# A change to a kernel

A Trainium2 kernel in raw Bass. Each change is traced through the code before it is run; then its result is given, and at the end why.

## The inputs

From the reference program:

~~~python
kernel_name = 'mk_perceiver_d1_seqx_r4_c2b384'
~~~

The reference program's inputs, by name, type and shape:

~~~text
x: float32 [32, 32, 256]
ctx_1024: float32 [32, 257, 256]
L0_xattn_Wq: float32 [256, 256]
L0_xattn_bq: float32 [256]
L0_xattn_Wk: float32 [256, 256]
L0_xattn_bk: float32 [256]
L0_xattn_Wv: float32 [256, 256]
L0_xattn_bv: float32 [256]
L0_attn_Wq: float32 [256, 1024]
L0_attn_Wk: float32 [256, 1024]
L0_attn_Wv: float32 [256, 1024]
L0_attn_Wo: float32 [1024, 256]
L0_attn_W_feat: float32 [64, 128]
L0_ffn_w1: float32 [1024, 256]
L0_ffn_w2: float32 [256, 1024]
~~~

## The kernel

This version passes the check below. Parts that the changes do not touch are left out, as marked.

~~~python
from contextlib import ExitStack
import concourse.bass as bass
import numpy as np
from concourse import mybir
F32 = mybir.dt.float32
F32R = mybir.dt.float32r
BF16 = mybir.dt.bfloat16
ALU = mybir.AluOpType
ACT = mybir.ActivationFunctionType
AX = mybir.AxisListType
P = 128
B, T, D = 32, 32, 256
L = 257
NG = B * T // P
BG = P // T
PT = 2 * T
DC = D // P
H, HD, NF = 16, 64, 128
E = H * HD
HALF_E = E // 2
PAIRS = H // 2
STEPS = 2 * PAIRS
HALF = NG // 2
TOK = HALF * P
VW = HD + 1
HID = 4 * D
HC = HID // P
LN_EPS, DEN_EPS, Q_EPS = 1e-5, 1e-6, 1e-5
# ... lines 29 to 35 stand in the diff
        def bank(name, shape, dt=F32):
            return stack.enter_context(nc.psum_tensor(name, shape, dt))
        base = (nc.sbuf_base + 63) // 64 * 64
        size = {F32: 4, F32R: 4, BF16: 2}
# ... lines 40 to 42 left out
            def take(self, name, shape, dt=F32):
                t = nc.alloc_sbuf_tensor_at(name, shape, dt, offset=self.at)
                self.at += (int(np.prod(shape[1:])) * size[dt] + 31) // 32 * 32
                return t
        keep = Region(base)
        res = keep.take("res", [P, NG, D])
        nT_hi = keep.take("nT_hi", [P, DC, NG * P], F32R)
        nT_lo = keep.take("nT_lo", [P, DC, NG * P], F32R)
        wp_raw = keep.take("wp_raw", [P, 2, DC, P])
        w1q = keep.take("w1q", [P, DC, HID], BF16)
        w2q = keep.take("w2q", [P, HC, D], BF16)
        ident = keep.take("ident", [P, P])
        identb = keep.take("identb", [P, P], BF16)
# ... lines 56 to 60 left out
        ones = keep.take("ones", [P, P])
        wp_hi = keep.take("wp_hi", [P, 2, DC, P], F32R)
        wp_lo = keep.take("wp_lo", [P, 2, DC, P], F32R)
        mh = keep.take("mh", [P, NG])
        lnm = keep.take("lnm", [P, 3, NG, 2])
        lnv = keep.take("lnv", [P, 3, NG])
        lnr = keep.take("lnr", [P, 3, NG])
        lns = keep.take("lns", [P, 3, NG, 6])
        sm = keep.take("sm", [P, 8, NG])
        wsum = keep.take("wsum", [P, 8])
# ... lines 71 to 73 left out
        bqk = keep.take("bqk", [P, 4, DC])
# ... lines 75 to 79 left out
        wv_hi = keep_v.take("wv_hi", [P, DC, E], F32R)
        wv_lo = keep_v.take("wv_lo", [P, DC, E], F32R)
# ... lines 82 to 90 left out
        z2 = Region(work_at)
        x_hi = [[z2.take(f"x_hi{h}{t}", [P, TOK], F32R) for t in range(2)] for h in range(2)]
        x_lo = [[z2.take(f"x_lo{h}{t}", [P, TOK], F32R) for t in range(2)] for h in range(2)]
        sq_hi = [[z2.take(f"sq_hi{h}{t}", [P, TOK], F32R) for t in range(2)] for h in range(2)]
        sq_lo = [[z2.take(f"sq_lo{h}{t}", [P, TOK], F32R) for t in range(2)] for h in range(2)]
        sq = [[z2.take(f"sq{h}{t}", [P, TOK]) for t in range(2)] for h in range(2)]
        w1_raw = z2.take("w1_raw", [P, DC, HID])
        w2_raw = z2.take("w2_raw", [P, HC, D])
        smk = [z2.take(f"smk{h}", [P, 2 * HALF, PT]) for h in range(2)]
        z = Region(work_at)
        wv_raw = z.take("wv_raw", [P, DC, E])
        xwq = z.take("xwq", [P, DC, D])
        xwk = z.take("xwk", [P, DC, D])
        xwv = z.take("xwv", [P, DC, D])
# ... lines 105 to 112 stand in the diff
        xT_lo = z.take("xT_lo", [P, DC, TOK], F32R)
        qkT = [z.take(f"qkT{i}", [P, DC, TOK]) for i in range(2)]
# ... lines 115 to 125 stand in the diff
        xr3 = z3.take("xr3", [P, D])
        aq = z3.take("aq", [P, D], BF16)
# ... lines 128 to 134 left out
        assert top <= nc.sbuf_usable_end, (top, nc.sbuf_usable_end)
        b0, b1, b2, b3 = (bank(f"b{i}", [P, 512]) for i in range(4))
# ... lines 137 to 155 stand in the diff
        ln_var = [sem(f"ln_var{i}") for i in range(3)]
        ln_rstd = [sem(f"ln_rstd{i}") for i in range(3)]
        ln_out = [sem(f"ln_out{i}") for i in range(3)]
        t_sum = sem("t_sum")
        xT_mm, xT_h, xT_l = sem("xT_mm"), sem("xT_h"), sem("xT_l")
        qk_mm, qk_cp = sem("qk_mm"), sem("qk_cp")
        sc_mm, sc_bias, sc_exp = sem("sc_mm"), sem("sc_bias"), sem("sc_exp")
        pT_mm, pT_cp = sem("pT_mm"), sem("pT_cp")
        av_mm, av_cp, avT_mm, avT_h, avT_l = (sem(n) for n in ("av_mm", "av_cp", "avT_mm", "avT_h", "avT_l"))
        wv_mm, x1_cp = sem("wv_mm"), sem("x1_cp")
        nT_mm, nT_h, nT_l = sem("nT_mm"), sem("nT_h"), sem("nT_l")
        v_mm, v_cp = sem("v_mm"), sem("v_cp")
        w_split = sem("w_split")
        a_mm = sem("a_mm")
        x_h, x_l = sem("x_h"), sem("x_l")
        sq_f, sq_h, sq_l = sem("sq_f"), sem("sq_h"), sem("sq_l")
# ... lines 172 to 181 left out
        def _(sp):
            def load_ctx(g):
                if g >= CB:
                    sp.wait_ge(sc_mm, g - CB + 1)
                sp.dma_start(cT[g % CB][:], ctxT[:, BG * g:BG * (g + 1), :].rearrange(
                    "(c p) b k -> p c b k", p=P)).then_inc(ld_cT[g % CB], 16)
                if g >= CB:
                    sp.wait_ge(av_mm, g - CB + 1)
                sp.dma_start(cn[g % CB][:], ctx[BG * g:BG * (g + 1), 0:2 * P, :].rearrange(
                    "b (p c) d -> p b c d", c=2)).then_inc(ld_cn[g % CB], 16)
            def load_pair(p):
# ... lines 193 to 218 stand in the diff
                load_ctx(g)
            sp.wait_ge(av_cp, NG)
            sp.dma_start(w1_raw[:], w1T.rearrange("(c p) n -> p c n", p=P)).then_inc(ld_w1, 16)
            sp.dma_start(w2_raw[:], w2T.rearrange("(c p) n -> p c n", p=P)).then_inc(ld_w2, 16)
            sp.dma_start(wo[:], aWo.rearrange("(c p) n -> p c n", p=P)).then_inc(ld_wo, 16)
# ... lines 224 to 227 left out
            for g in range(NG):
                sp.wait_ge(fin_r, g + 1)
                sp.dma_start(outv[g], fin[g % 2][:]).then_inc(stored[g % 2], 16)
            for s in stored:
                sp.wait_ge(s, 16 * NG // 2)
        @block.gpsimd
# ... lines 234 to 264 stand in the diff
                pool.wait_ge(ld_qk, p * 32 + 32)
                ones_c = ones[:].rearrange("p (c n) -> p c n", c=1).broadcast_to([P, DC, P])
                for t in range(2):
                    nc.gpsimd.tensor_tensor(wp_hi[:, t], wp_raw[:, t], ones_c, ALU.mult).then_inc(w_split, 1)
                for t in range(2):
                    pool.wait_ge(w_split, p * 4 + 1 + t)
# ... lines 271 to 282 stand in the diff
                    pool.wait_ge(sq_f, 2 * s + t + 1)
                    pool.wait_ge(sq_h, 2 * s + t + 1)
# ... lines 285 to 317 left out
                    round_a(i)
        @block.scalar
# ... lines 320 to 338 stand in the diff
                    act.wait_ge(pT_mm, g - 1)
                    act.wait_ge(av_cp, g - 1)
                nc.scalar.activation(prob[g % 2][:, 0:L], b1[:, 0:L], ACT.Exp, bias=sm[:, 2, g:g + 1],
                                     accum_out=sm[:, 3, g:g + 1]).then_inc(sc_exp, 1)
            def pTc(g):
                act.wait_ge(pT_mm, g + 1)
                if g >= 1:
                    act.wait_ge(av_mm, g)
                copy(pT[:], b3[:, 0:2 * P]).then_inc(pT_cp, 1)
            def avT(g):
# ... lines 349 to 358 stand in the diff
                    act.wait_ge(setup_pool, 2)
                copy(va[:, g, hh * 8:hh * 8 + 8, 0:HD], (b2[:], b6)[hh].rearrange("p (h d) -> p h d", d=HD)
                     ).then_inc(v_cp, 1)
            def weight_sum(n, raw, junk_out, load):
                act.wait_ge(load, 16)
                nc.scalar.activation(junk_out, raw, ACT.Abs, accum_out=wsum[:, n:n + 1]).then_inc(w_sum, 1)
            def squares(s):
                for t in range(2):
                    act.wait_ge(a_mm, s * 2 + 1 + t)
# ... lines 368 to 405 stand in the diff
                for t in range(2):
                    for a in range(2):
                        act.wait_ge(f_mm, 4 * s + 2 * t + a + 1)
                        nc.scalar.activation(phi[s % 2][t][a][:], (b2, b3)[a][:], ACT.Exp).then_inc(f_exp, 1)
            for i in range(1, STEPS + 1):
# ... lines 411 to 416 stand in the diff
                    act.wait_ge(o_mm, g - 1)
                copy(yT[g % 2][:, 0:4, :], b0[:]).then_inc(yT_a, 1)
# ... lines 419 to 461 left out
        def _(dve):
            count = [0]
            def link(ins):
                count[0] += 1
                ins.then_inc(dve_step, 1)
                dve.wait_ge(dve_step, count[0])
# ... lines 468 to 472 left out
            def stats(n, g0, g1):
                for g in range(g0, g1):
                    mark(nc.vector.bn_stats(lns[:, n, g, :], res[:, g, :]))
                settle()
                for g in range(g0, g1):
                    mark(nc.vector.bn_aggr(lnm[:, n, g, :], lns[:, n, g, :]))
                settle()
# ... lines 480 to 540 stand in the diff
                link(nc.vector.tensor_reduce(sm[:, 0, g:g + 1], b1[:, 0:L], AX.X, ALU.max))
                link(nc.vector.tensor_tensor(sm[:, 1, g:g + 1], sm[:, 0, g:g + 1], sm[:, 5, g:g + 1], ALU.add))
                nc.vector.tensor_tensor(sm[:, 2, g:g + 1], sm[:, 5, g:g + 1], sm[:, 1, g:g + 1],
                                        ALU.subtract).then_inc(sc_bias, 1)
            def avc(g):
                dve.wait_ge(av_mm, g + 1)
                if g >= 1:
                    dve.wait_ge(avT_mm, g)
                if g == 0:
                    dve.wait_ge(ld_cl, 16 * BG)
                nc.vector.scalar_tensor_tensor(out=av[:], in0=cl[:, g, :], scalar=prob[g % 2][:, L - 1:L],
# ... lines 552 to 567 stand in the diff
                mark(nc.vector.reciprocal(sm[:, 4, g:g + 1], sm[:, 3, g:g + 1]))
            def weight_scales():
                dve.wait_ge(w_bc, 1)
# ... lines 571 to 573 left out
                for at, half in ((4, 0.5), (6, -0.5)):
                    nc.vector.tensor_scalar(wsum[:, at:at + 2], wsum[:, 2:4], half, None, ALU.mult).then_inc(w_half, 1)
            def copies(s):
                for t in range(2):
# ... lines 578 to 616 stand in the diff
                    dve.wait_ge(n_mm, s - 1)
                nc.vector.tensor_tensor(
                    smk[s % 2][:], b45[:, s % 2, :].rearrange("p (g n) -> p g n", n=PT),
                    mask[:].rearrange("p (a n) -> p a n", a=1).broadcast_to([P, 2 * HALF, PT]),
                    ALU.mult).then_inc(s_mask, 1)
            def outputs(s):
# ... lines 623 to 630 left out
                for a in range(2):
                    nc.vector.tensor_tensor(
                        y[:, HALF * h:HALF * (h + 1), pair * P + a * HD:pair * P + (a + 1) * HD], acc[:, a, :, 0:HD],
                        rden[:, h, HALF * a:HALF * (a + 1)].rearrange("p (g o) -> p g o", o=1).broadcast_to([P, HALF, HD]),
                        ALU.mult).then_inc(n_y, 1)
# ... lines 636 to 642 stand in the diff
                if i >= 3:
                    outputs(i - 3)
# ... lines 645 to 697 left out
        def _(pe):
            def three(acc, l_hi, l_lo, r_hi, r_lo, first, last):
# ... lines 700 to 745 stand in the diff
                for c in range(DC):
                    for b in range(BG):
                        at = (g % HALF) * P + T * b
                        mm = pe.matmul(b1[T * b:T * (b + 1), 0:L], qkT[g // HALF][:, c, at:at + T],
                                       cT[g % CB][:, c, b, :], start=(c == 0), stop=(c == DC - 1))
                mm.then_inc(sc_mm, 1)
            def pTt(g):
                pe.wait_ge(sc_exp, g + 1)
                if g >= 1:
                    pe.wait_ge(pT_cp, g)
                for c in range(2):
                    mm = pe.transpose(b3[:, c * P:(c + 1) * P], prob[g % 2][:, c:2 * P:2], ident[:])
                mm.then_inc(pT_mm, 1)
            def avm(g):
                pe.wait_ge(pT_cp, g + 1)
                pe.wait_ge(ld_cn[g % CB], 16 * (g // CB + 1))
                if g >= 1:
                    pe.wait_ge(av_cp, g)
                for c in range(2):
                    for b in range(BG):
                        mm = pe.matmul(b4[T * b:T * (b + 1), 0:D], pT[:, c, T * b:T * (b + 1)],
                                       cn[g % CB][:, b, c, :], start=(c == 0), stop=(c == 1))
# ... lines 768 to 784 stand in the diff
                    mm = three(b0[:, 0:D], avT_hi[:, c, :], avT_lo[:, c, :], xwv_hi[:, c, :], xwv_lo[:, c, :],
                               c == 0, c == DC - 1)
                mm.then_inc(wv_mm, 1)
            def nT(g):
                pe.wait_ge(ln_out[1], g + 1)
# ... lines 790 to 802 stand in the diff
                    mm = three((b2[:], b6)[hh], nT_hi[:, c, g * P:(g + 1) * P], nT_lo[:, c, g * P:(g + 1) * P],
# ... lines 804 to 845 stand in the diff
                pe.wait_ge(sq_l, 2 * s + t + 1)
                terms = ((feat_hi, x_hi[h][t]), (feat_lo, x_hi[h][t]), (feat_hi, x_lo[h][t]),
                         (neg_half, sq_hi[h][t]), (neg_half, sq_lo[h][t]))
                for n, (w, v) in enumerate(terms):
                    for a in range(2):
                        if n == 0 and 4 * s + 2 * t + a >= 2:
                            pe.wait_ge(f_exp, 4 * s + 2 * t + a - 1)
                        rows = slice(HD * a, HD * (a + 1))
# ... lines 854 to 856 left out
            def attention(s):
# ... lines 858 to 861 left out
                for a in range(2):
                    for g in range(HALF):
                        for b in range(P // PT):
                            at = slice(g * P + b * PT, g * P + (b + 1) * PT)
# ... lines 866 to 868 left out
            def numerators(s):
# ... lines 870 to 873 left out
                for g in range(HALF):
                    for b, a in ((0, 0), (1, 1), (0, 1), (1, 0)):
                        keys = slice(PT * b, PT * (b + 1))
# ... lines 877 to 887 stand in the diff
            for i in range(2, STEPS):
                if i % 2 == 0:
                    pe.wait_ge(w_split, 2 * i + 4)
# ... lines 891 to 896 stand in the diff
                attention(i - 2)
# ... lines 898 to 973 left out
def kernel(**inputs):
# ... lines 975 to 977 left out
    ctx = a["ctx_1024"]
    rows = np.arange(P)
    key, query = rows[:, None] % PT, np.arange(PT)[None, :]
    causal = (key <= query) & (key // T == query // T)
    data = {
        "x": a["x"].reshape(B * T, D), "ctx": ctx, "ctxT": ctx.transpose(2, 0, 1),
        "xWq": a["L0_xattn_Wq"], "bq": a["L0_xattn_bq"].reshape(DC, P).T, "xWk": a["L0_xattn_Wk"], "bk": a["L0_xattn_bk"].reshape(DC, P).T,
        "xWvT": a["L0_xattn_Wv"].T, "bv": a["L0_xattn_bv"],
        "aWq": a["L0_attn_Wq"], "aWk": a["L0_attn_Wk"], "aWv": a["L0_attn_Wv"], "aWo": a["L0_attn_Wo"],
# ... lines 987 to 992 stand in the diff
    for name, v in data.items():
        v = np.ascontiguousarray(v)
# ... lines 995 to 1000 left out
~~~

## The check

Each version is built for the chip and then run in the instruction-level simulator with its race detector on. The run must end, and the outputs must be finite and agree with the reference within bounds. A version can fail by a data race, a semaphore race, a deadlock, NaN or inf, wrong values, a read of memory that it has not written, or a refusal by the build. The simulator fills memory that was never written with NaN and refuses most reads of bytes that still belong to an earlier tile.

## Change 1, to the kernel above

~~~diff
--- before.py
+++ after.py
@@ -29,7 +29,7 @@
 ROUND = 12582912.0
 CB = 3
 def build(nc, x, ctx, ctxT, xWq, bq, xWk, bk, xWvT, bv, aWq, aWk, aWv, aWo, Wf, w1T, w2T,
-          ident_d, mask_d, out):
+          ident_d, mask_d, seq_d, out):
     with ExitStack() as stack:
         def sem(name):
             return stack.enter_context(nc.semaphore(name))
@@ -105,8 +105,6 @@
         bvb = z.take("bvb", [P, D])
         m_hi = z.take("m_hi", [P, DC, D], F32R)
         m_lo = z.take("m_lo", [P, DC, D], F32R)
-        xwv_hi = z.take("xwv_hi", [P, DC, D], F32R)
-        xwv_lo = z.take("xwv_lo", [P, DC, D], F32R)
         v1b = z.take("v1b", [P, D + 2])
         xn = z.take("xn", [P, HALF, D])
         xT_hi = z.take("xT_hi", [P, DC, TOK], F32R)
@@ -115,11 +113,14 @@
         prob = [z.take(f"prob{i}", [P, L + 3]) for i in range(2)]
         pT = z.take("pT", [P, 2, P])
         cl = z.take("cl", [P, NG, D])
+        z.at = max(z.at, z2.at - 2 * size[F32] * 2 * HALF * PT)
+        xn2 = [z.take(f"xn2_{i}", [P, D]) for i in range(2)]
         z.at = max(z.at, z2.at)
+        xwv_hi = z.take("xwv_hi", [P, DC, D], F32R)
+        xwv_lo = z.take("xwv_lo", [P, DC, D], F32R)
         av = z.take("av", [P, D])
         avT_hi = z.take("avT_hi", [P, DC, P], F32R)
         avT_lo = z.take("avT_lo", [P, DC, P], F32R)
-        xn2 = [z.take(f"xn2_{i}", [P, D]) for i in range(2)]
         z3 = Region(work_at)
         yT = [z3.take(f"yT{i}", [P, HC, P]) for i in range(2)]
         xn3 = z3.take("xn3", [P, D])
@@ -137,19 +138,23 @@
         b45 = bank("b45", [P, 2, 512])
         b67 = bank("b67", [P, 2, 512])
         b4, b5, b6, b7 = b45[:, 0, :], b45[:, 1, :], b67[:, 0, :], b67[:, 1, :]
-        def xT_bank(g):
-            return b7 if g in (1, 3) else b6
-        def qk_bank(h, c):
-            return ((b0, b2), (b2, b6))[h][c][:, :]
-        ld_x = [sem(f"ld_x{i}") for i in range(2)]
-        ld_c, ld_small, ld_wv, ld_xwv, ld_w1, ld_w2, ld_qk, ld_wo, ld_cl = (
-            sem(n) for n in ("ld_consts", "ld_small", "ld_wv", "ld_xwv", "ld_w1", "ld_w2",
+        def qk_bank(j, m):
+            return (b7, b6)[m][:, 0:D] if j < 2 else b7[:, m * D:(m + 1) * D]
+        def proj_bank(s, t):
+            return (b5, b7)[t] if s == 0 else (b0, b1)[t][:]
+        ld_x = [sem(f"ld_x{i}") for i in range(3)]
+        ld_m, ld_bq, ld_bk, ld_ident, ld_bv = (sem(n) for n in ("ld_m", "ld_bq", "ld_bk", "ld_ident", "ld_bv"))
+        ld_c, ld_wv, ld_xwv, ld_w1, ld_w2, ld_qk, ld_wo, ld_cl = (
+            sem(n) for n in ("ld_consts", "ld_wv", "ld_xwv", "ld_w1", "ld_w2",
                              "ld_qk", "ld_wo", "ld_cl"))
         ld_cT = [sem(f"ld_cT{i}") for i in range(CB)]
         ld_cn = [sem(f"ld_cn{i}") for i in range(CB)]
         stored = [sem(f"stored{i}") for i in range(2)]
         dve_step = sem("dve_step")
-        setup_mm, setup_cp, setup_pool, setup_dve = (sem(n) for n in ("setup_mm", "setup_cp", "setup_pool", "setup_dve"))
+        setup_pool, setup_dve = sem("setup_pool"), sem("setup_dve")
+        m_mm, m_h, m_l = sem("m_mm"), sem("m_h"), sem("m_l")
+        u_mm, u_cp, v1_mm, v1_cp, id_cp = (sem(n) for n in ("u_mm", "u_cp", "v1_mm", "v1_cp", "id_cp"))
+        res_b = sem("res_b")
         wv_h, wv_l = sem("wv_h"), sem("wv_l")
         split1, w_sum, w_bc, w_scale, w_half, w_low, w_quant = (
             sem(n) for n in ("split1", "w_sum", "w_bc", "w_scale", "w_half", "w_low", "w_quant"))
@@ -193,26 +198,19 @@
                 for t, w in enumerate((aWq, aWk)):
                     sp.dma_start(wp_raw[:, t], w.rearrange("(c p) n -> p c n", p=P)[:, :, p * P:(p + 1) * P]
                                  ).then_inc(ld_qk, 16)
-            for h in range(2):
-                sp.dma_start(res[:, HALF * h:HALF * (h + 1), :], x.rearrange("(g p) d -> p g d", p=P)[
-                    :, HALF * h:HALF * (h + 1), :]).then_inc(ld_x[h], 16)
-            sp.dma_start(xwq[:], xWq.rearrange("(c p) d -> p c d", p=P)).then_inc(ld_small, 16)
-            sp.dma_start(xwk[:], xWk.rearrange("(c p) d -> p c d", p=P)).then_inc(ld_small, 16)
-            sp.dma_start(bqk[:, 0, :], bq).then_inc(ld_small, 16)
-            sp.dma_start(bqk[:, 1, :], bk).then_inc(ld_small, 16)
-            sp.dma_start(ident[:], ident_d).then_inc(ld_c, 16)
+            def load_x(n, g0, g1):
+                sp.dma_start(res[:, g0:g1, :], x.rearrange("(g p) d -> p g d", p=P)[:, g0:g1, :]).then_inc(ld_x[n], 16)
+            load_x(0, 0, 2)
+            sp.dma_start(xwk[:], xWk.rearrange("(c p) d -> p c d", p=P)).then_inc(ld_m, 16)
+            load_x(1, 2, 4)
+            load_ctx(0)
+            load_x(2, 4, NG)
+            load_ctx(1)
+            sp.dma_start(wv_raw[:], aWv.rearrange("(c p) n -> p c n", p=P)).then_inc(ld_wv, 16)
+            load_ctx(2)
             sp.dma_start(mask[:], mask_d).then_inc(ld_c, 16)
             sp.dma_start(feat[0:HD, :], Wf).then_inc(ld_c, 16)
             sp.dma_start(feat[HD:P, :], Wf).then_inc(ld_c, 16)
-            load_ctx(0)
-            for b in range(BG):
-                sp.dma_start(cl[T * b:T * (b + 1), :, :], ctx[:, 2 * P, :].rearrange(
-                    "(g b) d -> b g d", b=BG)[b:b + 1].broadcast_to([T, NG, D])).then_inc(ld_cl, 16)
-            sp.dma_start(xwv[:], xWvT.rearrange("(c p) d -> p c d", p=P)).then_inc(ld_xwv, 16)
-            sp.dma_start(bvb[:], bv.rearrange("(a d) -> a d", a=1).broadcast_to([P, D])).then_inc(ld_xwv, 16)
-            load_ctx(1)
-            load_ctx(2)
-            sp.dma_start(wv_raw[:], aWv.rearrange("(c p) n -> p c n", p=P)).then_inc(ld_wv, 16)
             for g in range(3, NG):
                 if g == NG - 2:
                     load_pair(0)
@@ -234,31 +232,38 @@
         def _(pool):
             nc.gpsimd.memset(ones[:], 1.0).then_inc(setup_pool, 1)
             nc.gpsimd.memset(va[:, :, :, HD:VW], 1.0).then_inc(setup_pool, 1)
-            pool.wait_ge(setup_dve, 1)
-            for h in range(2):
-                pool.wait_ge(ln_var[0], h + 1)
-                nc.gpsimd.tensor_tensor(lnr[:, 0, HALF * h:HALF * (h + 1)], lnv[:, 0, HALF * h:HALF * (h + 1)],
-                                        mh[:, 0:HALF], ALU.pow).then_inc(ln_rstd[0], 1)
+            def x_rstd(j):
+                pool.wait_ge(ln_var[0], j + 1)
+                nc.gpsimd.tensor_tensor(lnr[:, 0, 2 * j:2 * j + 2], lnv[:, 0, 2 * j:2 * j + 2],
+                                        mh[:, 0:2], ALU.pow).then_inc(ln_rstd[0], 1)
             def add_bias(g):
                 pool.wait_ge(ln_out[0], g + 1)
                 if g == 0:
-                    pool.wait_ge(ld_xwv, 32)
-                nc.gpsimd.tensor_tensor(res[:, g, :], res[:, g, :], bvb[:], ALU.add).then_inc(setup_pool, 1)
+                    pool.wait_ge(ld_bv, 16)
+                nc.gpsimd.tensor_tensor(res[:, g, :], res[:, g, :], bvb[:], ALU.add).then_inc(res_b, 1)
             def rstd(n, g):
                 pool.wait_ge(ln_var[n], g + 1)
                 nc.gpsimd.tensor_tensor(lnr[:, n, g:g + 1], lnv[:, n, g:g + 1], mh[:, 0:1],
                                         ALU.pow).then_inc(ln_rstd[n], 1)
-            add_bias(0)
-            pool.wait_ge(ld_xwv, 32)
+            def x2_norm(g):
+                pool.wait_ge(ln_rstd[1], g + 1)
+                if g >= 2:
+                    pool.wait_ge(nT_mm, g - 1)
+                nc.gpsimd.tensor_scalar(xn2[g % 2][:], res[:, g, :], lnm[:, 1, g, 0:1], lnr[:, 1, g:g + 1],
+                                        ALU.subtract, ALU.mult).then_inc(ln_out[1], 1)
+            pool.wait_ge(setup_dve, 1)
+            x_rstd(0)
+            x_rstd(1)
+            pool.wait_ge(ln_out[0], 4)
+            pool.wait_ge(ld_xwv, 16)
             nc.gpsimd.tensor_copy(xwv_hi[:], xwv[:]).then_inc(split1, 1)
             pool.wait_ge(split1, 1)
-            nc.gpsimd.tensor_tensor(xwv_lo[:], xwv[:], xwv_hi[:].bitcast(F32), ALU.subtract).then_inc(split1, 1)
-            add_bias(1)
-            def split_wv(hh):
-                pool.wait_ge(wv_h, hh + 1)
-                cols = slice(HALF_E * hh, HALF_E * (hh + 1))
-                nc.gpsimd.tensor_tensor(wv_lo[:, :, cols], wv_raw[:, :, cols], wv_hi[:, :, cols].bitcast(F32),
-                                        ALU.subtract).then_inc(wv_l, 1)
+            for c in range(DC):
+                nc.gpsimd.tensor_tensor(xwv_lo[:, c], xwv[:, c], xwv_hi[:, c].bitcast(F32),
+                                        ALU.subtract).then_inc(split1, 1)
+            for g in range(3):
+                add_bias(g)
+            x_rstd(2)
             def split_pair(p, waits):
                 if waits is not None:
                     pool.wait_ge(a_mm, waits)
@@ -271,12 +276,16 @@
                     nc.gpsimd.tensor_tensor(wp_lo[:, t], wp_raw[:, t], wp_hi[:, t].bitcast(F32),
                                             ALU.subtract).then_inc(w_split, 1)
             for g in range(NG):
-                if g + 2 < NG:
-                    add_bias(g + 2)
                 rstd(1, g)
-                if g < 2:
-                    split_wv(g)
-                if g == NG - 2:
+                x2_norm(g)
+                if g == 0:
+                    add_bias(3)
+                if g == 1:
+                    x_rstd(3)
+                if 2 <= g < 4:
+                    add_bias(2 * g)
+                    add_bias(2 * g + 1)
+                if g == 4:
                     split_pair(0, None)
             def squares_low(s):
                 for t in range(2):
@@ -320,19 +329,20 @@
         def _(act):
             def copy(dst, src):
                 return nc.scalar.activation(dst, src, ACT.Copy)
-            def xT(g):
-                act.wait_ge(xT_mm, g + 1)
-                if g == HALF:
-                    act.wait_ge(qk_mm, 2)
-                copy(xT_hi[:, :, (g % HALF) * P:(g % HALF + 1) * P], xT_bank(g)[:, 0:D].rearrange(
-                    "p (c n) -> p c n", c=DC)).then_inc(xT_h, 1)
-            def qk(h):
-                for c in range(DC):
-                    act.wait_ge(qk_mm, 2 * h + c + 1)
-                    if h == 0 and c == 0:
-                        act.wait_ge(setup_cp, 4)
-                    nc.scalar.activation(qkT[h][:, c, :], qk_bank(h, c), ACT.Identity,
-                                         bias=bqk[:, 2, c:c + 1]).then_inc(qk_cp, 1)
+            def xT(j):
+                act.wait_ge(xT_mm, j + 1)
+                if j >= 2:
+                    act.wait_ge(qk_mm, 2 * j - 2)
+                copy(xT_hi[:, :, (j % 2) * 2 * P:(j % 2 + 1) * 2 * P], b5.rearrange("p (c n) -> p c n", c=DC)
+                     ).then_inc(xT_h, 1)
+            def qk(j):
+                at = (j % 2) * 2 * P
+                for m in range(DC):
+                    act.wait_ge(qk_mm, 2 * j + m + 1 if j < 2 else 2 * j + 2)
+                    if j == 0 and m == 0:
+                        act.wait_ge(u_cp, 1)
+                    nc.scalar.activation(qkT[j // 2][:, m, at:at + 2 * P], qk_bank(j, m), ACT.Identity,
+                                         bias=bqk[:, 2, m:m + 1]).then_inc(qk_cp, 1)
             def exp(g):
                 act.wait_ge(sc_bias, g + 1)
                 if g >= 2:
@@ -349,10 +359,10 @@
                 act.wait_ge(avT_mm, g + 1)
                 if g >= 1:
                     act.wait_ge(wv_mm, g)
-                copy(avT_hi[:], b5[:, 0:D]).then_inc(avT_h, 1)
+                copy(avT_hi[:], b4[:, D:2 * D]).then_inc(avT_h, 1)
             def nT(g):
                 act.wait_ge(nT_mm, g + 1)
-                copy(nT_hi[:, :, g * P:(g + 1) * P], b7[:, 0:D]).then_inc(nT_h, 1)
+                copy(nT_hi[:, :, g * P:(g + 1) * P], b0[:, D:2 * D]).then_inc(nT_h, 1)
             def vcopy(g, hh):
                 act.wait_ge(v_mm, 2 * g + hh + 1)
                 if g == 0:
@@ -368,38 +378,51 @@
                     if s >= 2:
                         act.wait_ge(sq_l, 2 * (s - 2) + t + 1)
                         act.wait_ge(f_mm, 4 * (s - 2) + 2 * t + 2)
-                    nc.scalar.activation(sq[s % 2][t][:], (b0, b1)[t][:], ACT.Square).then_inc(sq_f, 1)
-                    nc.scalar.activation(sq_hi[s % 2][t][:], (b0, b1)[t][:], ACT.Square).then_inc(sq_h, 1)
+                    nc.scalar.activation(sq[s % 2][t][:], proj_bank(s, t), ACT.Square).then_inc(sq_f, 1)
+                    nc.scalar.activation(sq_hi[s % 2][t][:], proj_bank(s, t), ACT.Square).then_inc(sq_h, 1)
             def split_wv(hh):
                 if hh == 0:
                     act.wait_ge(ld_wv, 16)
                 cols = slice(HALF_E * hh, HALF_E * (hh + 1))
                 copy(wv_hi[:, :, cols], wv_raw[:, :, cols]).then_inc(wv_h, 1)
-            for g in range(HALF):
-                xT(g)
+            act.dma_start(xwq[:], xWq.rearrange("(c p) d -> p c d", p=P)).then_inc(ld_m, 16)
+            act.dma_start(bqk[:, 0, :], bq).then_inc(ld_bq, 16)
+            act.dma_start(ident[:], ident_d).then_inc(ld_ident, 16)
+            act.dma_start(bqk[:, 1, :], bk).then_inc(ld_bk, 16)
+            act.dma_start(xwv[:], xWvT.rearrange("(c p) d -> p c d", p=P)).then_inc(ld_xwv, 16)
+            for b in range(BG):
+                act.dma_start(cl[T * b:T * (b + 1), :, :], ctx[:, 2 * P, :].rearrange(
+                    "(g b) d -> b g d", b=BG)[b:b + 1].broadcast_to([T, NG, D])).then_inc(ld_cl, 16)
+            act.dma_start(bvb[:], bv.rearrange("(a d) -> a d", a=1).broadcast_to([P, D])).then_inc(ld_bv, 16)
+            act.wait_ge(m_mm, 1)
+            copy(m_hi[:], b4.rearrange("p (c d) -> p c d", c=DC)).then_inc(m_h, 1)
+            xT(0)
             qk(0)
-            for i in range(NG + 4):
-                if 0 <= i - 4 < NG:
-                    nT(i - 4)
+            xT(1)
+            for i in range(NG + 2):
                 if 0 <= i - 1 < NG:
-                    pTc(i - 1)
+                    avT(i - 1)
+                if i < NG:
+                    exp(i)
+                if i == 0:
+                    qk(1)
                 if 0 <= i - 2 < NG:
-                    avT(i - 2)
-                if i < HALF:
-                    xT(HALF + i)
-                if i < NG:
-                    exp(i)
-                if i == 2 or i == 3:
-                    split_wv(i - 2)
-                if i == NG + 3:
-                    weight_sum(0, w1_raw[:], w1q[:], ld_w1)
+                    vcopy(i - 2, 0)
+                if i < NG:
+                    pTc(i)
+                if i == 0 or i == 1:
+                    split_wv(i)
+                if i == 1 or i == 3:
+                    xT((i + 3) // 2)
+                if i == 2 or i == 4:
+                    qk((i + 2) // 2)
+                if i == NG + 1:
                     squares(0)
-                if 0 <= i - 4 < NG:
-                    vcopy(i - 4, 0)
-                    vcopy(i - 4, 1)
-                if i == HALF - 1:
-                    qk(1)
-            weight_sum(1, w2_raw[:], w2q[:], ld_w2)
+                if 0 <= i - 2 < NG:
+                    vcopy(i - 2, 1)
+                if 0 <= i - 1 < NG:
+                    nT(i - 1)
+            weight_sum(0, w1_raw[:], w1q[:], ld_w1)
             def features(s):
                 if s >= 2:
                     act.wait_ge(s_mm, s - 1)
@@ -411,6 +434,8 @@
                 if i < STEPS:
                     squares(i)
                 features(i - 1)
+                if i == 1:
+                    weight_sum(1, w2_raw[:], w2q[:], ld_w2)
             def yTc(g):
                 act.wait_ge(yT_mm, 2 * g + 1)
                 if g >= 2:
@@ -480,61 +505,59 @@
                 nc.vector.tensor_scalar(lnv[:, n, g0:g1], lnm[:, n, g0:g1, 1], LN_EPS, None,
                                         ALU.add).then_inc(ln_var[n], 1)
             def normalise(dst, n, g):
-                dve.wait_ge(ln_rstd[n], g // HALF + 1 if n == 0 else g + 1)
+                dve.wait_ge(ln_rstd[n], g // 2 + 1 if n == 0 else g + 1)
                 return nc.vector.tensor_scalar(dst, res[:, g, :], lnm[:, n, g, 0:1], lnr[:, n, g:g + 1],
                                                ALU.subtract, ALU.mult)
             def x_norm(g):
                 if g >= HALF:
-                    dve.wait_ge(xT_mm, g - HALF + 1)
+                    dve.wait_ge(xT_mm, (g - HALF) // 2 + 1)
                     dve.wait_ge(t_sum, g - HALF + 1)
                 normalise(xn[:, g % HALF, :], 0, g).then_inc(ln_out[0], 1)
-            def xT(g):
-                dve.wait_ge(xT_h, g + 1)
-                if g == HALF:
-                    dve.wait_ge(qk_mm, 2)
-                at = slice((g % HALF) * P, (g % HALF + 1) * P)
-                nc.vector.tensor_tensor(xT_lo[:, :, at], xT_bank(g)[:, 0:D].rearrange("p (c n) -> p c n", c=DC),
+            def xT(j):
+                dve.wait_ge(xT_h, j + 1)
+                if j >= 2:
+                    dve.wait_ge(qk_mm, 2 * j - 2)
+                at = slice((j % 2) * 2 * P, (j % 2 + 1) * 2 * P)
+                nc.vector.tensor_tensor(xT_lo[:, :, at], b5.rearrange("p (c n) -> p c n", c=DC),
                                         xT_hi[:, :, at].bitcast(F32), ALU.subtract).then_inc(xT_l, 1)
             def t_dot(g):
                 dve.wait_ge(ln_out[0], g + 1)
-                dve.wait_ge(xT_mm, g + 1)
+                dve.wait_ge(xT_mm, g // 2 + 1)
                 nc.vector.tensor_tensor_reduce(xn[:, g % HALF, :], xn[:, g % HALF, :], v1b[:, 0:D], 1.0, 0.0, ALU.mult,
                                                ALU.add, sm[:, 6, g:g + 1]).then_inc(t_sum, 1)
+            def t_bias(j):
+                t_dot(2 * j)
+                t_dot(2 * j + 1)
+                dve.wait_ge(t_sum, 2 * j + 2)
+                link(nc.vector.tensor_scalar(sm[:, 5, 2 * j:2 * j + 2], sm[:, 6, 2 * j:2 * j + 2],
+                                             v1b[:, D:D + 1], None, ALU.add))
             nc.vector.memset(mh[:], -0.5).then_inc(setup_dve, 1)
             nc.vector.memset(neg_half[:].bitcast(F32), -0.5).then_inc(setup_dve, 1)
             dve.wait_ge(ld_x[0], 16)
-            stats(0, 0, HALF)
+            stats(0, 0, 2)
+            x_norm(0)
+            x_norm(1)
             dve.wait_ge(ld_x[1], 16)
-            stats(0, HALF, NG)
-            for g in range(HALF):
-                x_norm(g)
-            dve.wait_ge(ld_c, 64)
-            nc.vector.tensor_copy(identb[:], ident[:]).then_inc(setup_cp, 1)
-            dve.wait_ge(setup_mm, 1)
-            nc.vector.tensor_copy(m_hi[:], b4.rearrange("p (c d) -> p c d", c=DC)).then_inc(setup_cp, 1)
-            dve.wait_ge(setup_cp, 2)
+            stats(0, 2, 4)
+            dve.wait_ge(m_h, 1)
             nc.vector.tensor_tensor(m_lo[:], b4.rearrange("p (c d) -> p c d", c=DC), m_hi[:].bitcast(F32),
-                                    ALU.subtract).then_inc(setup_cp, 1)
-            dve.wait_ge(setup_mm, 2)
-            nc.vector.tensor_copy(bqk[:, 2, :], b5[:, 260:260 + 2 * DC].rearrange("p (c t) -> p c t", c=DC)[:, :, 0]
-                                  ).then_inc(setup_cp, 1)
-            nc.vector.tensor_copy(v1b[:], b5[:, 0:D + 2]).then_inc(setup_cp, 1)
-            for g in range(HALF):
-                xT(g)
-            dve.wait_ge(setup_cp, 5)
-            for g in range(HALF):
-                t_dot(g)
-            def t_bias(h):
-                dve.wait_ge(t_sum, HALF * (h + 1))
-                link(nc.vector.tensor_scalar(sm[:, 5, HALF * h:HALF * (h + 1)], sm[:, 6, HALF * h:HALF * (h + 1)],
-                                             v1b[:, D:D + 1], None, ALU.add))
+                                    ALU.subtract).then_inc(m_l, 1)
+            xT(0)
+            x_norm(2)
+            x_norm(3)
+            dve.wait_ge(u_mm, 1)
+            nc.vector.tensor_copy(bqk[:, 2, :], b2[:, 0:2 * DC].rearrange("p (c t) -> p c t", c=DC)[:, :, 0]
+                                  ).then_inc(u_cp, 1)
+            dve.wait_ge(v1_mm, 1)
+            nc.vector.tensor_copy(v1b[:], b3[:, 0:D + 2]).then_inc(v1_cp, 1)
+            dve.wait_ge(v1_cp, 1)
             t_bias(0)
-            x_norm(HALF)
+            xT(1)
             def avT(g):
                 dve.wait_ge(avT_h, g + 1)
                 if g >= 1:
                     dve.wait_ge(wv_mm, g)
-                nc.vector.tensor_tensor(avT_lo[:], b5[:, 0:D], avT_hi[:].bitcast(F32),
+                nc.vector.tensor_tensor(avT_lo[:], b4[:, D:2 * D], avT_hi[:].bitcast(F32),
                                         ALU.subtract).then_inc(avT_l, 1)
             def softmax_bias(g):
                 dve.wait_ge(sc_mm, g + 1)
@@ -552,16 +575,12 @@
                                                in1=b4[:, 0:D], op0=ALU.mult, op1=ALU.add).then_inc(av_cp, 1)
             def x1(g):
                 dve.wait_ge(wv_mm, g + 1)
-                dve.wait_ge(setup_pool, 3 + g)
+                dve.wait_ge(res_b, g + 1)
                 nc.vector.scalar_tensor_tensor(out=res[:, g, :], in0=b0[:, 0:D], scalar=sm[:, 4, g:g + 1],
                                                in1=res[:, g, :], op0=ALU.mult, op1=ALU.add).then_inc(x1_cp, 1)
-            def x2_norm(g):
-                if g >= 2:
-                    dve.wait_ge(nT_mm, g - 1)
-                normalise(xn2[g % 2][:], 1, g).then_inc(ln_out[1], 1)
             def nT(g):
                 dve.wait_ge(nT_h, g + 1)
-                nc.vector.tensor_tensor(nT_lo[:, :, g * P:(g + 1) * P], b7[:, 0:D].rearrange("p (c n) -> p c n", c=DC),
+                nc.vector.tensor_tensor(nT_lo[:, :, g * P:(g + 1) * P], b0[:, D:2 * D].rearrange("p (c n) -> p c n", c=DC),
                                         nT_hi[:, :, g * P:(g + 1) * P].bitcast(F32), ALU.subtract).then_inc(nT_l, 1)
             def inverse_sum(g):
                 dve.wait_ge(sc_exp, g + 1)
@@ -578,39 +597,60 @@
                     dve.wait_ge(sq_h, 2 * s + t + 1)
                     if s >= 2:
                         dve.wait_ge(f_mm, 4 * (s - 2) + 2 * t + 2)
-                    nc.vector.tensor_copy(x_hi[s % 2][t][:], (b0, b1)[t][:]).then_inc(x_h, 1)
+                    nc.vector.tensor_copy(x_hi[s % 2][t][:], proj_bank(s, t)).then_inc(x_h, 1)
                     dve.wait_ge(x_h, 2 * s + t + 1)
-                    nc.vector.tensor_tensor(x_lo[s % 2][t][:], (b0, b1)[t][:], x_hi[s % 2][t][:].bitcast(F32),
+                    nc.vector.tensor_tensor(x_lo[s % 2][t][:], proj_bank(s, t), x_hi[s % 2][t][:].bitcast(F32),
                                             ALU.subtract).then_inc(x_l, 1)
             def split_features():
                 link(nc.vector.tensor_copy(feat_hi[:], feat[:]))
                 mark(nc.vector.tensor_tensor(feat_lo[:], feat[:], feat_hi[:].bitcast(F32), ALU.subtract))
-            for i in range(NG + 4):
-                if 0 <= i - 2 < NG:
+            def split_wv_low(hh, c):
+                dve.wait_ge(wv_h, hh + 1)
+                cols = slice(HALF_E * hh, HALF_E * (hh + 1))
+                nc.vector.tensor_tensor(wv_lo[:, c, cols], wv_raw[:, c, cols], wv_hi[:, c, cols].bitcast(F32),
+                                        ALU.subtract).then_inc(wv_l, 1)
+            for i in range(NG + 2):
+                if i < NG:
+                    softmax_bias(i)
+                if 0 <= i - 1 < NG:
+                    avT(i - 1)
+                if i == 0:
+                    t_bias(1)
+                    stats(0, 4, 6)
+                if i == 1:
+                    split_wv_low(0, 0)
+                if i == 2:
+                    split_wv_low(1, 0)
+                    split_wv_low(1, 1)
+                if i == 3:
+                    x_norm(6)
+                    x_norm(7)
+                if i == 3 or i == 4:
+                    t_bias(i - 1)
+                if i < NG:
+                    inverse_sum(i)
+                if 0 <= i - 1 < NG:
                     settle()
-                    avc(i - 2)
-                if 0 <= i - 4 < NG:
-                    nT(i - 4)
-                if 0 <= i - 2 < NG:
-                    avT(i - 2)
-                if i < HALF:
-                    xT(HALF + i)
-                if i < NG:
-                    softmax_bias(i)
-                    inverse_sum(i)
-                if 0 <= i - 2 < NG:
-                    x1(i - 2)
-                    dve.wait_ge(x1_cp, i - 1)
-                    stats(1, i - 2, i - 1)
-                    x2_norm(i - 2)
-                if i < HALF:
-                    t_dot(HALF + i)
-                    if i < HALF - 1:
-                        x_norm(HALF + i + 1)
-                    else:
-                        t_bias(1)
-                if i == HALF:
+                    x1(i - 1)
+                    dve.wait_ge(x1_cp, i)
+                    stats(1, i - 1, i)
+                if i == 2:
+                    stats(0, 6, 8)
+                if i == 1 or i == 3:
+                    xT((i + 3) // 2)
+                if i < NG:
+                    avc(i)
+                if i == 0:
+                    x_norm(4)
+                    x_norm(5)
+                if i == 1:
+                    split_wv_low(0, 1)
+                if i == 5:
+                    nc.vector.tensor_copy(identb[:], ident[:]).then_inc(id_cp, 1)
+                    dve.wait_ge(ld_c, 48)
                     split_features()
+                if 0 <= i - 1 < NG:
+                    nT(i - 1)
             def masked(s):
                 dve.wait_ge(s_mm, s + 1)
                 if s >= 2:
@@ -636,7 +676,7 @@
             copies(0)
             for i in range(1, STEPS):
                 copies(i)
-                if i == 1:
+                if i == 2:
                     weight_scales()
                 if i >= 2:
                     masked(i - 2)
@@ -700,46 +740,59 @@
                 pe.matmul(acc, l_hi, r_lo, start=first, stop=False)
                 pe.matmul(acc, l_lo, r_hi, start=False, stop=False)
                 return pe.matmul(acc, l_hi, r_hi, start=False, stop=last)
-            pe.wait_ge(ld_small, 64)
+            def warm(n):
+                for _ in range(n):
+                    pe.matmul(b1[:, 0:P], ones[:], ones[:], start=True, stop=True)
+            pe.wait_ge(setup_pool, 1)
+            warm(20)
+            pe.wait_ge(ld_m, 32)
             for m in range(DC):
                 for c in range(DC):
                     mm = pe.matmul(b4[:, m * D:(m + 1) * D], xwq[:, c, m * P:(m + 1) * P], xwk[:, c, :],
                                    start=(c == 0), stop=(c == DC - 1))
-            mm.then_inc(setup_mm, 1)
-            for c in range(DC):
-                pe.matmul(b5[:, 0:D], bqk[:, 1, c:c + 1].broadcast_to([P, P]), xwq[:, c, :],
-                          start=(c == 0), stop=(c == DC - 1))
-            for c in range(DC):
-                pe.matmul(b5[:, D:D + 2], bqk[:, 1, c:c + 1].broadcast_to([P, P]),
-                          bqk[:, 0, c:c + 1].broadcast_to([P, 2]), start=(c == 0), stop=(c == DC - 1))
-            for m in range(DC):
+            mm.then_inc(m_mm, 1)
+            def bias_u():
+                pe.wait_ge(ld_bq, 16)
+                for m in range(DC):
+                    for c in range(DC):
+                        mm = pe.matmul(b2[:, 2 * m:2 * m + 2], xwk[:, c, m * P:(m + 1) * P],
+                                       bqk[:, 0, c:c + 1].broadcast_to([P, 2]), start=(c == 0), stop=(c == DC - 1))
+                mm.then_inc(u_mm, 1)
+            def bias_v1():
+                pe.wait_ge(ld_bk, 16)
                 for c in range(DC):
-                    mm = pe.matmul(b5[:, 260 + 2 * m:262 + 2 * m], xwk[:, c, m * P:(m + 1) * P],
+                    pe.matmul(b3[:, 0:D], bqk[:, 1, c:c + 1].broadcast_to([P, P]), xwq[:, c, :],
+                              start=(c == 0), stop=(c == DC - 1))
+                for c in range(DC):
+                    mm = pe.matmul(b3[:, D:D + 2], bqk[:, 1, c:c + 1].broadcast_to([P, P]),
                                    bqk[:, 0, c:c + 1].broadcast_to([P, 2]), start=(c == 0), stop=(c == DC - 1))
-            mm.then_inc(setup_mm, 1)
-            def xT(g):
-                pe.wait_ge(ln_out[0], g + 1)
-                if g == 0:
-                    pe.wait_ge(ld_c, 64)
-                if g >= 2:
-                    pe.wait_ge(xT_l, g - 1 if g < HALF else g)
-                for c in range(DC):
-                    mm = pe.transpose(xT_bank(g)[:, c * P:(c + 1) * P], xn[:, g % HALF, c * P:(c + 1) * P], ident[:])
+                mm.then_inc(v1_mm, 1)
+            def xT(j):
+                pe.wait_ge(ln_out[0], 2 * j + 2)
+                if j == 0:
+                    pe.wait_ge(ld_ident, 16)
+                if j >= 1:
+                    pe.wait_ge(xT_l, j)
+                for k in range(2):
+                    for c in range(DC):
+                        mm = pe.transpose(b5[:, c * D + k * P:c * D + (k + 1) * P],
+                                          xn[:, (2 * j + k) % HALF, c * P:(c + 1) * P], ident[:])
                 mm.then_inc(xT_mm, 1)
-            def qk(h):
-                pe.wait_ge(xT_l, HALF * (h + 1))
-                if h == 0:
-                    pe.wait_ge(setup_cp, 3)
+            def qk(j):
+                pe.wait_ge(xT_l, j + 1)
+                if j == 0:
+                    pe.wait_ge(m_l, 1)
+                if j >= 1:
+                    pe.wait_ge(qk_cp, 2 * j)
+                at = slice((j % 2) * 2 * P, (j % 2 + 1) * 2 * P)
                 for m in range(DC):
-                    if h == 1:
-                        pe.wait_ge(qk_cp, 2)
                     for c in range(DC):
-                        mm = three(qk_bank(h, m), m_hi[:, c, m * P:(m + 1) * P], m_lo[:, c, m * P:(m + 1) * P],
-                                   xT_hi[:, c, :], xT_lo[:, c, :], c == 0, c == DC - 1)
+                        mm = three(qk_bank(j, m), m_hi[:, c, m * P:(m + 1) * P], m_lo[:, c, m * P:(m + 1) * P],
+                                   xT_hi[:, c, at], xT_lo[:, c, at], c == 0, c == DC - 1)
                     mm.then_inc(qk_mm, 1)
             def scores(g):
-                if g == 0 or g == HALF:
-                    pe.wait_ge(qk_cp, 2 * (g // HALF) + 2)
+                if g % 2 == 0:
+                    pe.wait_ge(qk_cp, g + 2)
                 pe.wait_ge(ld_cT[g % CB], 16 * (g // CB + 1))
                 if g >= 1:
                     pe.wait_ge(sc_exp, g)
@@ -768,17 +821,15 @@
                 mm.then_inc(av_mm, 1)
             def avTt(g):
                 pe.wait_ge(av_cp, g + 1)
-                if g == 0:
-                    pe.wait_ge(setup_cp, 5)
                 if g >= 1:
                     pe.wait_ge(avT_l, g)
                 for c in range(DC):
-                    mm = pe.transpose(b5[:, c * P:(c + 1) * P], av[:, c * P:(c + 1) * P], ident[:])
+                    mm = pe.transpose(b4[:, D + c * P:D + (c + 1) * P], av[:, c * P:(c + 1) * P], ident[:])
                 mm.then_inc(avT_mm, 1)
             def wv(g):
                 pe.wait_ge(avT_l, g + 1)
                 if g == 0:
-                    pe.wait_ge(split1, 2)
+                    pe.wait_ge(split1, 3)
                 if g >= 1:
                     pe.wait_ge(x1_cp, g)
                 for c in range(DC):
@@ -790,13 +841,13 @@
                 if g >= 1:
                     pe.wait_ge(nT_l, g)
                 for c in range(DC):
-                    mm = pe.transpose(b7[:, c * P:(c + 1) * P], xn2[g % 2][:, c * P:(c + 1) * P], ident[:])
+                    mm = pe.transpose(b0[:, D + c * P:D + (c + 1) * P], xn2[g % 2][:, c * P:(c + 1) * P], ident[:])
                 mm.then_inc(nT_mm, 1)
             def values(g, hh):
                 pe.wait_ge(nT_l, g + 1)
                 if g == 0:
-                    pe.wait_ge(wv_l, hh + 1)
-                    pe.wait_ge(qk_cp, 4)
+                    pe.wait_ge(wv_l, 2 * hh + 2)
+                    pe.wait_ge((u_cp, qk_cp)[hh], (1, 4)[hh])
                 if g >= 1:
                     pe.wait_ge(v_cp, 2 * g + hh - 1)
                 for c in range(DC):
@@ -804,42 +855,49 @@
                                wv_hi[:, c, 512 * hh:512 * (hh + 1)], wv_lo[:, c, 512 * hh:512 * (hh + 1)],
                                c == 0, c == DC - 1)
                 mm.then_inc(v_mm, 1)
-            def project(s, h):
-                for t in range(2):
+            def project(s, h, ts=(0, 1)):
+                for t in ts:
                     for c in range(DC):
-                        mm = three((b0, b1)[t][:], wp_hi[:, t, c, :], wp_lo[:, t, c, :],
+                        mm = three(proj_bank(s, t), wp_hi[:, t, c, :], wp_lo[:, t, c, :],
                                    nT_hi[:, c, TOK * h:TOK * (h + 1)], nT_lo[:, c, TOK * h:TOK * (h + 1)],
                                    c == 0, c == DC - 1)
                     mm.then_inc(a_mm, 1)
-            for g in range(HALF):
-                xT(g)
+            xT(0)
+            bias_u()
+            warm(4)
             qk(0)
-            for i in range(NG + 4):
+            bias_v1()
+            xT(1)
+            for i in range(NG + 2):
+                if i < NG:
+                    scores(i)
+                if i == 0:
+                    qk(1)
                 if 0 <= i - 1 < NG:
-                    pTt(i - 1)
+                    avTt(i - 1)
                 if 0 <= i - 2 < NG:
-                    avTt(i - 2)
-                if i < NG:
-                    scores(i)
-                if i < HALF:
-                    xT(HALF + i)
-                if 0 <= i - 4 < NG:
-                    values(i - 4, 0)
+                    values(i - 2, 0)
+                if 0 <= i - 1 < NG:
+                    wv(i - 1)
+                if i == 1 or i == 3:
+                    xT((i + 3) // 2)
+                if i == 2 or i == 4:
+                    qk((i + 2) // 2)
+                if i < NG:
+                    pTt(i)
                 if 0 <= i - 2 < NG:
-                    wv(i - 2)
+                    values(i - 2, 1)
+                if i == NG:
+                    pe.wait_ge(w_split, 4)
+                    pe.wait_ge(xT_l, 4)
+                    project(0, 0, (0,))
+                if i < NG:
+                    avm(i)
                 if 0 <= i - 1 < NG:
-                    avm(i - 1)
-                if 0 <= i - 4 < NG:
-                    values(i - 4, 1)
-                if i == HALF - 1:
-                    qk(1)
-                if 0 <= i - 3 < NG:
-                    nT(i - 3)
-                if i == NG + 2:
-                    pe.wait_ge(w_split, 4)
-                    pe.wait_ge(x1_cp, NG)
-                    pe.wait_ge(sc_exp, NG)
-                    project(0, 0)
+                    nT(i - 1)
+                if i == NG:
+                    pe.wait_ge(qk_cp, 8)
+                    project(0, 0, (1,))
             def exponents(s, t):
                 h = s % 2
                 pe.wait_ge(x_l, 2 * s + t + 1)
@@ -877,11 +935,7 @@
                         mm = pe.matmul(b67[keys, a, g * VW:(g + 1) * VW], smk[h][keys, a * HALF + g, :],
                                        va[keys, HALF * h + g, pair * 2 + a, :], start=True, stop=True)
                 mm.then_inc(n_mm, 1)
-            pe.wait_ge(x_l, 2)
-            pe.wait_ge(sq_h, 2)
             project(1, 1)
-            pe.wait_ge(w_sum, 2)
-            pe.matmul(b5[:, 508:510], ones[:], wsum[:, 0:2], start=True, stop=True).then_inc(w_bc, 1)
             pe.wait_ge(v_cp, 2 * NG - 1)
             exponents(0, 0)
             exponents(0, 1)
@@ -891,6 +945,9 @@
                 pe.wait_ge(x_l, 2 * i)
                 pe.wait_ge(sq_h, 2 * i)
                 project(i, i % 2)
+                if i == 2:
+                    pe.wait_ge(w_sum, 2)
+                    pe.matmul(b5[:, 508:510], ones[:], wsum[:, 0:2], start=True, stop=True).then_inc(w_bc, 1)
                 exponents(i - 1, 0)
                 if i == 3:
                     pe.wait_ge(w_scale, 1)
@@ -987,6 +1044,7 @@
         "Wf": a["L0_attn_W_feat"], "w1T": a["L0_ffn_w1"].T, "w2T": a["L0_ffn_w2"].T,
         "ident_d": np.eye(P, dtype=np.float32),
         "mask_d": causal.astype(np.float32) / NF,
+        "seq_d": (rows[:, None] // T == np.arange(BG)[None, :]).astype(np.float32),
     }
     nc = bacc.Bacc("TRN2", target_bir_lowering=False, num_devices=1)
     arrays, args = {}, {}
~~~

### Trace

1. Hunks, in order.
   - `build` gains `seq_d`; data gains `seq_d`.
   - `xwv_hi/lo` and `xn2` move inside `z`.
   - `qk_bank` uses b7/b6. `proj_bank` uses b5/b7 for s=0 and b0/b1 later.
   - `ld_x` becomes three semaphores, and `setup_mm` and `setup_cp` are replaced by new ones.
   - SP: x arrives in three loads. Small loads move to the ACT queue.
   - Pool: four `x_rstd`, `x2_norm`, `res_b`.
   - ACT: `xT(j)`/`qk(j)` by pairs; avT reads b4 upper half, nT reads b0 upper half.
   - DVE: stats by pairs, `t_bias(j)`, `split_wv_low`, a new loop of NG+2 trips.
   - PE: `warm`, `bias_u`, `bias_v1`, new loop order, `project(0,...)` in parts, w_bc at i == 2.

2. Space and overlap. Printed z takes through `cl` sum to 52320 bytes. z2 is 61440, with smk the last 4096. So `z.at` becomes 57344, and xn2 covers 57344 to 59392, exactly smk0, which is written only after the last `nT`. Then xwv_hi starts at 61440, beyond z2. `w1_raw` spans 40960 to 49152 and `w2_raw` to 57344; they cover qkT's tail, prob, pT and cl, whose last readers precede `sp.wait_ge(av_cp, NG)`. The z end grows by 2048; the total with unprinted regions cannot be formed.

3. Does the shared b4 collide? `avm(i)` writes b4[:, 0:D] and waits `av_cp`. The upper half is read by ACT then DVE for g = i-1, and PE has already passed `wv(i-1)` with `pe.wait_ge(avT_l, g + 1)`. `avTt(g)` waits `av_cp` g+1, so DVE's read of the lower half is over. The m readers of b4 end at `m_l`, which `qk(0)` waits on. The Trainium skill's rule to guard PSUM by bank is met here.

4. Does the shared b0 collide? `wv(i-1)` writes the lower half after `values(i-2, 0)`, which waits `nT_l` i-1, so the readers of nT(i-2) are done; at i=1 there is none. `nT(g)` waits `ln_out[1]` g+1, produced behind `x1(g)`. Both halves hold closed groups, so a `start` clearing the bank's bits harms no open sum.

5. b5, b6, b7. `xT(j)` fills b5 after `xT_l` j. `qk` for j<2 uses b7 then b6, after `qk_cp` 2j; for j>=2 both halves are in b7, and ACT waits 2j+2, so no read meets a write. `values(0,1)` takes b6 after `qk_cp` 4. `project(0,0,(0,))` takes b5 after `xT_l` 4, and t=1 takes b7 after `qk_cp` 8. `project(1,1)` has lost its `x_l`/`sq_h` waits, but it now writes b0/b1, freed by `nT_l` 8 and `sc_exp` 8. w_bc writes b5 at i=2, after `x_l` 4; attention(1), the next b5 user, follows the `w_scale` wait at i=3. These close.

6. b2 and b3. `bias_u` is read before `u_cp` 1, on which `values(0,0)` waits. `bias_v1` in b3 is copied before softmax_bias(0), and pTt(0) waits on `sc_exp` 1, behind that.

7. Deadlock, first trips. PE: xT(0) needs `ln_out[0]` 2, and DVE's x_norm(0), (1) need `ln_rstd[0]` 1 from Pool's `x_rstd(0)` on `ln_var[0]` 1. At i=0 DVE ends with x_norm(4), (5) needing `ln_rstd[0]` 3. Pool reaches `x_rstd(2)` after `ln_out[0]` 4 and add_bias 0 to 2, then `ln_var[0]` 3 from DVE's own `stats(0, 4, 6)`, earlier in that trip. At i=3 x_norm(6) needs `ln_rstd[0]` 4: Pool's g == 1 trip needs `ln_var[1]` 2 and `ln_var[0]` 4, both made at DVE i=2. PE xT(2) at i=1 needs `ln_out[0]` 6 (DVE i=0); xT(3) at i=3 needs 8, made before DVE blocks on that trip. No cycle.

8. Deadlock, late trips. weight_sum(1) comes after features(0), which needs exponents(0), issued before PE's loop. PE at i=2 waits `w_sum` 2 after project(2); DVE's weight_scales follows copies(2). No printed cycle; Pool's unprinted rounding waits cannot be judged.

9. Loads against their readers. xwk and xwq: `ld_m` 32. bq: `ld_bq`. ident: `ld_ident`. bk: `ld_bk`. xwv: `ld_xwv` 16. bvb: `ld_bv`. cl: 64. mask and feat: `ld_c` 48. Now x: `load_x(0, 0, 2)`, `load_x(1, 2, 4)`, `load_x(2, 4, NG)` increment `ld_x[0]`, `ld_x[1]`, `ld_x[2]`. DVE waits `ld_x[0]` before `stats(0, 0, 2)` and `ld_x[1]` before `stats(0, 2, 4)`. Who waits on `ld_x[2]`?

10. At i == 0 the DVE lines are `t_bias(1)` and `stats(0, 4, 6)`, directly. `stats` opens with `bn_stats(lns[:, n, g, :], res[:, g, :])` and holds no load wait. At i=2 `stats(0, 6, 8)` is bare too. No printed line waits on `ld_x[2]`, and that entry did not exist before, so an unchanged line could hardly name it. Before the change, `ld_x[1]` covered groups 4 to 7.

11. Could another semaphore order it? Before `stats(0, 4, 6)`, DVE has passed softmax_bias(0), hence `sc_mm` 1, hence `ld_cT[0]` 16. That load is issued by `load_ctx(0)`, before `load_x(2, 4, NG)`, so its completion says nothing of the later DMA. The Trainium skill's DMA page says completion is not FIFO per issuing engine, and the full 16 on `ld_x[2]` would show that this load has landed. Pool's `add_bias` sits behind `ln_out[0]`, downstream of these stats, and adds no wait on the load. So the write of res[:, 4:8, :] and DVE's read of res[:, 4, :] are unordered.

12. Remaining new operands. Pool's `tensor_scalar` for xn2 reads and writes SBUF only, so the GpSimd ban on PSUM is respected. `x2_norm` reuses xn2 after `nT_mm` g-1. `wv_l` reaches 4, and `values(0, hh)` waits 2 and 4: increments run (0,0), (0,1), (1,0), (1,1), matching. `seq_d` is never read.

13. Weighing. The missing wait on `ld_x[2]` exists on every schedule. Late arrival would read unwritten res, but the load is issued early and softmax work for g=0 comes first, so the data probably lands in time; the race detector should still report DMA write against DVE read. Forecast: a data race on `res[:, 4:8, :]`, met first at `stats(0, 4, 6)`.

Verdict before the run: it fails with a data race (chance of passing: 4 in 100).

### Result

The version failed with a data race.

~~~text
RaceCondition: Single-core race (core 0)
READ(res_49) without proper synchronization with prior op WRITE(res_49) that updates ld_x2 to 16, but this READ only waited on ld_x2 >= 0. The prior op is SDMA packets on HWDGE queue of SP (qSPDynamicHW) engines 0,1,2,3,4,5,6,7,8,9,10,11,12,13,14,15 (#5 on engine 0).
Prior Instruction I-164 :  SP DMACopy out=[dt.float32@res_49_set+1024:[[2048, 128], [256, 4], [1, 256]]] in=[dt.float32@in_x_set+131072:[[256, 128], [32768, 4], [1, 256]]] queue=qSPDynamicHW mode=Copy oob_is_err=True cce_op=AluOpType.bypass single_packet=False ant_dge_precooked=True  update:S[ld_x2]+=16
Current Instruction I-1262 : DVE BNStats wait:S[dve_step]>=12 out=[dt.float32@lns_69_set+24:[[144, 128], [1, 6]]] in=[dt.float32@res_49_set+1024:[[2048, 128], [1, 256]]]  update:S[dve_step]++1
~~~

## Trying a fix

Steps 10 and 11 already found this fault. I-164 is `load_x(2, 4, NG)`, whose completion raises `ld_x2` to 16; I-1262 is the first `bn_stats` of `stats(0, 4, 6)`, with `ld_x2 >= 0`. One wait there also covers `stats(0, 6, 8)`.

~~~diff
--- before.py
+++ after.py
@@ -617,4 +617,5 @@
                 if i == 0:
                     t_bias(1)
+                    dve.wait_ge(ld_x[2], 16)
                     stats(0, 4, 6)
                 if i == 1:
~~~

The full 16 on `ld_x[2]` shows that groups 4 to 7 have landed before either late `stats` call. The load sits early on the SP queue, behind `load_ctx(0)`, whose first use waits on nothing, so the wait closes no cycle. No count or byte total moves. The remaining risk is a fault hidden behind the race, such as left-out readers of `identb`, since no printed line waits on `id_cp`. Chance of passing: 88 in 100.

The patched version passed the check.

The run confirms that the wait on `ld_x[2]` closes the race and that no second fault stood behind it in this check; the patched version was not run on a chip. The patch cures the fault. It gives up only DVE starting `stats(0, 4, 6)` before the load has landed. The forecast's doubt about readers of `identb` rested on left-out lines, and this run raised no fault there.

## Why change 1 failed

The deciding rule is the Trainium skill's, from its DMA page: only the full 16 shows that all of a DMA's data landed, and completion is not FIFO per issuing engine.

Before the change, the second load of x covered groups 4 to 7, and `dve.wait_ge(ld_x[1], 16)` stood before `stats(0, HALF, NG)`.

A chip is exposed too: if the load is late, DVE takes statistics over stale bytes. Stale values on a chip were not run.

The trace in hindsight. Steps 9 to 11 decided it, and these findings hold: they matched the `ld_x` entries to their waits, found none for `ld_x[2]`, and showed that `sc_mm` 1 and `ld_cT[0]` do not order the load. The recounts hold as well: 52320, 57344 and 61440 bytes in step 2, `ln_rstd[0]` at 3 and 4 in step 7, and the `wv_l` order in step 12.

Step 10 inferred that no left-out line waits on `ld_x[2]`; the message bears that out for the DVE read. Step 2's total and step 8's Pool waits rested on left-out lines. The patched version, which adds only this wait, settles the doubts of steps 2 to 8 for the simulator.

To carry over. When one load is split into several with a semaphore each, list every new semaphore and find the wait that orders the first uses of the bytes it covers. That wait may stand on the using engine, or on another engine whose later signal the user waits for. A wait on an earlier load from the same issuing engine does not stand in for it.
